# A change to a kernel

A Trainium2 kernel in raw Bass for eight cores. Each change is traced through the code before it is run; then its result is given, and at the end why.

## The inputs

From the reference program:

~~~python
kernel_name = 'mk_recurrent_d2_jaxref_r8_0f5d6e'
~~~

The reference program's inputs, by name, type and shape, before any split over the cores:

~~~text
L0_attn_x: float32 [2, 1024, 128]
L0_attn_w_qkv: float32 [384, 128]
L0_attn_w_out: float32 [128, 128]
L0_attn_b_out: float32 [128]
L0_ffn_gamma1: float32 [128]
L0_ffn_Wq: float32 [128, 128]
L0_ffn_bq: float32 [128]
L0_ffn_Wdown: float32 [128, 64]
L0_ffn_bdown: float32 [64]
L0_ffn_Wup: float32 [64, 256]
L0_ffn_bup: float32 [256]
L0_ffn_Wo: float32 [128, 128]
L0_ffn_bo: float32 [128]
L0_ffn_gamma2: float32 [128]
L0_ffn_Wg: float32 [128, 8]
L0_ffn_bg: float32 [8]
L0_ffn_We: float32 [8, 128, 128]
L1_attn_Wq: float32 [128, 128]
L1_attn_Aq: float32 [128, 8]
L1_attn_Bq: float32 [8, 128]
L1_attn_Wk: float32 [128, 128]
L1_attn_Ak: float32 [128, 8]
L1_attn_Bk: float32 [8, 128]
L1_attn_Wv: float32 [128, 128]
L1_attn_Av: float32 [128, 8]
L1_attn_Bv: float32 [8, 128]
L1_attn_Wp: float32 [128, 128]
L1_ffn_ln1_g: float32 [128]
L1_ffn_ln1_b: float32 [128]
L1_ffn_w1: float32 [512, 128]
L1_ffn_b1: float32 [512]
L1_ffn_ln2_g: float32 [512]
L1_ffn_ln2_b: float32 [512]
L1_ffn_w2: float32 [128, 512]
L1_ffn_b2: float32 [128]
~~~

## The kernel

This version passes the check below. Parts that the changes do not touch are left out, as marked.

~~~python
import concourse.bass as bass
from concourse import mybir
from contextlib import ExitStack
F32 = mybir.dt.float32
BF16 = mybir.dt.bfloat16
ALU = mybir.AluOpType
ACT = mybir.ActivationFunctionType
AX = mybir.AxisListType
NCORES = 8
B, N, D, H = 2, 1024, 128, 16
HD = D // H
P = 128
NT = N // P
PIECES = 2
QT = PIECES
TP = NT // PIECES
W = TP * P
SHARE = NCORES // B
L = 64
E = 8
HID = 512
HC = HID // P
R = 8
QUAD = 4
NQ = H // QUAD
OUT = HD + 1
BANK = 512
LIN = BANK // (D + H)
PARTS = 3
BLOCK = PARTS * HD
ROW_ALIBI = PARTS * BLOCK
ROW_MAX = ROW_ALIBI + PARTS
ROWS = ROW_MAX + 2 * PARTS
# ... lines 34 to 40 stand in the diff
LN_EPS = 1e-5
RMS_EPS = 1e-6
LOWEST = -3.0e38
ROUND = 1.5 * 2 ** 23
A_IDENT, A_LIN, A_WQ, A_MASK, A_PICK = 0, P, P + 3 * D, P + 4 * D, P + 4 * D + H
A_V = A_PICK + QUAD * OUT
V_G1, V_G2, V_BO, V_LN1G, V_LN1B, V_LN2G, V_LN2B = 0, 1, 2, 3, 4, 5, 5 + HC
V_COLS = 5 + 2 * HC
# ... lines 49 to 53 left out
M_IDENT, M_KQ, M_QK = 0, P, P + MASKED
M_COLS = M_QK + W
BIAS_ROWS = 32 * (PARTS - 1) + 1
def need(eng, sem, n):
    if n > 0:
        eng.wait_ge(sem, n)
def mixer_kernel(nc, a, out):
    with ExitStack() as c:
        def sb(name, shape, dt=F32):
            return c.enter_context(nc.sbuf_tensor(name, shape, dt))
# ... lines 64 to 73 left out
        cols = w_a[:, A_V:A_V + V_COLS]
# ... lines 75 to 84 left out
        pick = w_a[:, A_PICK:A_PICK + QUAD * OUT]
        masks = sb("masks", [P, M_COLS], BF16)
        ident_bf = masks[:, M_IDENT:M_IDENT + P]
        mask_kq = masks[:, M_KQ:M_KQ + MASKED]
        mask_qk = masks[:, M_QK:M_QK + W]
# ... lines 90 to 116 left out
        prod = sb("prod", [P, 2, 2, H * H * HD])
# ... lines 118 to 136 left out
        y_sb = sb("y_sb", [P, QT, D])
        gy = sb("gy", [P, QT, D])
        sgy = sb("sgy", [P, QT, D])
# ... lines 140 to 142 left out
        vr1 = sb("vr1", [P, QT])
        rln1 = sb("rln1", [P, QT])
        parts_q = sb("parts_q", [P, PARTS, QT * P], BF16)
        parts_k = sb("parts_k", [P, PIECES, PARTS, W], BF16)
        b_qkv = sb("b_qkv", [P, 3 * D + E])
        qa = sb("qa", [ROWS, QT, H, P], BF16)
        ka = sb("ka", [ROWS, PIECES, H, W], BF16)
        vg = sb("vg", [P, NT, H, 32])
        m = sb("m", [P, len(PASSES), H])
        mpart = sb("mpart", [P, 2, PARTS, OCT], BF16)
        mrest = sb("mrest", [P, 2, 2, OCT])
# ... lines 154 to 160 stand in the diff
        o_sb = sb("o_sb", [P, QT, D])
        asum = sb("asum", [P, 2])
        mean = sb("mean", [P, 2])
        inv = sb("inv", [P, 2])
# ... lines 165 to 167 left out
        be2_rep = sb("be2_rep", [P, HC, P])
        hst6 = sb("hst6", [P, QT, 6])
        hmv = sb("hmv", [P, QT, 2])
        hve = sb("hve", [P, QT])
# ... lines 172 to 179 stand in the diff
        p_B = psum("p_B", 1)
        p_F = psum("p_F", 1)
        p_C = psum("p_C", 1)
        p_M = psum("p_M", 2)
        p_X = psum("p_X", 1)
        p_S = psum("p_S", 2)
        t_o, t_x2, c_x2, c_g = (
            p_F[:, 0:P], p_F[:, P:2 * P], p_F[:, 2 * P:3 * P], p_F[:, 3 * P + 1:3 * P + 1 + E])
# ... lines 188 to 194 stand in the diff
        m_bank = (p_M[:, 0:BANK], p_M[:, BANK:2 * BANK])
        x_in = [sem(f"x_in{i}") for i in range(2)]
        wa_in, bq_in, lin_in, wb_in, wc_in, ops_in = sem("wa_in"), sem("bq_in"), sem("lin_in"), sem("wb_in"), sem("wc_in"), sem("ops_in")
# ... lines 198 to 207 left out
        projB, qkv_ok, p1_ok, s1_ok, mx_ok, sub_ok, exp_ok, sum_ok, rs_ok, p2_ok, or_ok, on_ok = (sem(n) for n in (
            "projB", "qkv_ok", "p1_ok", "s1_ok", "mx_ok", "sub_ok", "exp_ok", "sum_ok", "rs_ok", "p2_ok", "or_ok", "on_ok"))
# ... lines 210 to 218 left out
        stored_q = [sem(f"stored_q{i}") for i in range(QT)]
        stored_k = [sem(f"stored_k{i}") for i in range(PIECES)]
        rows_q = [sem(f"rows_q{i}") for i in range(QT)]
        rows_k = [[sem(f"rows_k{i}_{g}") for g in range(NQ)] for i in range(PIECES)]
# ... lines 223 to 226 left out
        m_in = [sem(f"m_in{i}") for i in range(UNITS // OCT)]
        e_ps, e_ok, pv_ps, o_evac, out_ps, rd_ok, o_norm = (sem(n) for n in (
            "e_ps", "e_ok", "pv_ps", "o_evac", "out_ps", "rd_ok", "o_norm"))
        mall_ok, fac_d, fac_ok, both_ok = sem("mall_ok"), sem("fac_d"), sem("fac_ok"), sem("both_ok")
# ... lines 231 to 233 left out
        EARLY, LATE, L1W, OPS = 3, 2, 3, 4 + TP
        STEPS = NT + 6
        GROUPS = [(0, 2), (2, NT)]
        T_GROUPS = [(0, 2), (2, TP), (TP, NT)]
        LIN_GROUPS = [(t, min(t + LIN, NT)) for t in range(0, NT, LIN)]
# ... lines 239 to 245 stand in the diff
        def stats_group(t):
            return 0 if t < GROUPS[0][1] else 1
        def t_group(t):
            return [t < hi for _, hi in T_GROUPS].index(True)
        def rows_at(t):
            return slice(t * P, (t + 1) * P)
        Q0, K0, Q1, K1 = range(2 * PIECES)
        def split_parts(n):
            return parts_q[:, :, rows_at(n // 2)] if n in (Q0, Q1) else parts_k[:, n // 2]
        def split_width(n):
            return P if n in (Q0, Q1) else W
        def split_bank(n):
            return (p_B if n == K1 else s_bank[1])[:, 0:split_width(n)]
        BANK_ORDER = []
        for u in range(UNITS):
            BANK_ORDER.append(("unit", u))
            if u > 0 and u % OCT == 0:
                BANK_ORDER.append(("maxima", u // OCT - 1))
        BANK_ORDER.append(("maxima", UNITS // OCT - 1))
        def unit_bank(u):
            return s_bank[BANK_ORDER.index(("unit", u)) % 2]
        def maxima_bank(oct_):
            return s_bank[BANK_ORDER.index(("maxima", oct_)) % 2][0:PARTS * OCT, 0:P // 2].bitcast(BF16)
        def wait_bank(eng, kind, i):
            k = BANK_ORDER.index((kind, i))
            if k >= 2:
                before, j = BANK_ORDER[k - 2]
                if before == "unit":
# ... lines 274 to 282 stand in the diff
            first = GROUPS[0][1]
            sp.dma_start(x_sb[:, 0:first, :], x_d[:, 0:first, :]).then_inc(x_in[0], 16)
            sp.dma_start(down[:], a["down"]).then_inc(wa_in, 16)
            sp.dma_start(x_sb[:, first:NT, :], x_d[:, first:NT, :]).then_inc(x_in[1], 16)
# ... lines 287 to 294 left out
            sp.dma_start(ident_bf, masks_d[:, 0:P]).then_inc(ops_in, 16)
            for k in range(TP):
                sp.dma_start(mask_kq[:, AT[k]:AT[k] + WIDTH[k]],
                             masks_d[:, P + k * P + FIRST_Q[k]:P + (k + 1) * P]).then_inc(ops_in, 16)
            sp.dma_start(mask_qk, masks_d[:, P + W:P + 2 * W]).then_inc(ops_in, 16)
            sp.dma_start(ka[ROW_ALIBI:ROWS], a["k_rows"].bitcast(BF16)).then_inc(ops_in, 16)
            sp.dma_start(qa[ROW_ALIBI:ROW_MAX].rearrange("r q h t -> r (q h t)"),
                         a["q_rows"].bitcast(BF16).rearrange("r h n -> r (h n)")).then_inc(ops_in, 16)
            def store_query(qt, part):
                sp.wait_ge((part1, part2, part3)[part], 2 * qt + 1)
                for copy in range(PARTS):
                    sp.dma_start(split_q[qt, part, copy], parts_q[:, part, rows_at(qt)]).then_inc(stored_q[qt], 16)
            def load_query(qt):
                sp.wait_ge(stored_q[qt], 16 * PARTS * PARTS)
                sp.dma_start(qa[0:ROW_ALIBI, qt].rearrange("r h t -> r (h t)"),
                             split_q[qt].rearrange("a c (d h) t -> (a c d) (h t)", d=HD)).then_inc(rows_q[qt], 16)
            def store_key(piece, part):
                sp.wait_ge((part1, part2, part3)[part], 2 * piece + 2)
                sp.dma_start(split_k[piece, part], parts_k[:, piece, part]).then_inc(stored_k[piece], 16)
            def load_key(piece, g):
                sp.wait_ge(stored_k[piece], 16 * PARTS)
                heads = slice(g * QUAD, (g + 1) * QUAD)
                src = split_k[piece].rearrange("a (d h) t -> (a d) h t", d=HD)[:, heads].rearrange("r h t -> r (h t)")
                for block in range(PARTS):
# ... lines 319 to 326 stand in the diff
                                 mrows[part * OCT:(part + 1) * OCT, oct_ % 2, :]).then_inc(m_in[oct_], 16)
            def store_output(qt):
                sp.wait_ge(y1_ok, qt + 1)
                sp.dma_start(out_t[:, qt, :], sgy[:, qt, :]).then_inc(out_done, 16)
            def all_stored():
                sp.wait_ge(out_done, 16 * QT)
            out_t = out.rearrange("(k p) d -> p k d", p=P)
            for part in range(PARTS):
                store_query(0, part)
            load_query(0)
            for part in range(PARTS):
                store_key(0, part)
            for g in range(NQ):
                load_key(0, g)
            for part in range(PARTS):
# ... lines 342 to 344 left out
            for part in range(PARTS):
                store_key(1, part)
            for g in range(NQ):
# ... lines 348 to 354 left out
        def _(v):
# ... lines 356 to 361 left out
            def statistics(group):
# ... lines 363 to 370 left out
                nc.vector.tensor_scalar(ve[:, lo:hi], mv[:, lo:hi, 1], LN_EPS, None, ALU.add).then_inc(ve_ok, 1)
                if group > 0:
                    nc.vector.tensor_scalar(nm[:, lo:hi], mv[:, lo:hi, 0], -1.0, None, ALU.mult).then_inc(nm_ok, 1)
# ... lines 374 to 421 left out
            def output_bias_parts():
# ... lines 423 to 425 left out
                for part in range(PARTS):
                    row = b_parts[32 * part:32 * part + 1]
# ... lines 428 to 432 left out
            def linear_quotients(group):
# ... lines 434 to 444 left out
                for j in range(n):
                    last = nc.vector.tensor_tensor(lin[:, b, j * D:(j + 1) * D].rearrange("p (h m) -> p h m", m=HD),
# ... lines 447 to 542 left out
            def ternary_weights():
# ... lines 544 to 546 left out
                for n in range(2):
                    nc.vector.tensor_scalar(w[n], w[n], inv[:, n:n + 1], ROUND, ALU.mult, ALU.add).then_inc(w1_v, 1)
# ... lines 549 to 551 left out
                for n in range(2):
                    nc.vector.tensor_scalar(w[n], w[n], 1.0, mean[:, n:n + 1], ALU.min, ALU.mult).then_inc(w1_v, 1)
            def ffn_bias(part):
                at, wide = (0, HID) if part == 0 else (HID, D)
                v.wait_ge(w1_ps, 3 + part)
                nc.vector.tensor_tensor(b_ffn[:, at:at + wide], p_X[:, 0:wide], b_ffn[:, at:at + wide], ALU.add).then_inc(w1_v, 1)
            def split_rest(n):
                v.wait_ge(part1, n + 1)
                nc.vector.tensor_tensor(split_bank(n), split_bank(n), split_parts(n)[:, 0], ALU.subtract).then_inc(rest_ok, 1)
            def split_last(n):
                parts = split_parts(n)
                v.wait_ge(part2, n + 1)
                nc.vector.tensor_tensor(parts[:, 2], split_bank(n), parts[:, 1], ALU.subtract).then_inc(part3, 1)
            def second_norm_factor():
                v.wait_ge(ve1_ok, TP + 1)
                nc.vector.reciprocal(vr1[:], ve1[:].rearrange("p (q t) -> p q t", t=TP)[:, :, 0]).then_inc(vr1_ok, 1)
                v.wait_ge(vr1_ok, 1)
                nc.vector.tensor_tensor(vr1[:], vr1[:], mv1[:].rearrange("p (q t) c -> p q t c", t=TP)[:, :, 0, 1], ALU.mult).then_inc(vr1_ok, 1)
                v.wait_ge(vr1_ok, 2)
                nc.vector.tensor_scalar(vr1[:], vr1[:], LN_EPS, None, ALU.add).then_inc(vr1_ok, 1)
            def hidden(qt):
                v.wait_ge(r_ln1, 1)
                v.wait_ge(ph_ok, qt + 1)
                v.wait_ge(w1_v, 11)
                v.wait_ge(so_ps, len(LIN_GROUPS))
                nc.vector.scalar_tensor_tensor(h[:, qt, :], p_X[:], rln1[:, qt:qt + 1],
                                               b_ffn[:, 0:HID], ALU.mult, ALU.add).then_inc(h_ok, 1)
            def hidden_statistics(qt):
                v.wait_ge(gelu_ok, qt + 1)
                nc.vector.bn_stats(hst6[:, qt, :], h[:, qt, :]).then_inc(hst, 1)
                v.wait_ge(hst, 3 * qt + 1)
                nc.vector.bn_aggr(hmv[:, qt, :], hst6[:, qt, :]).then_inc(hst, 1)
                v.wait_ge(hst, 3 * qt + 2)
                nc.vector.tensor_scalar(hve[:, qt:qt + 1], hmv[:, qt, 1:2], LN_EPS, None, ALU.add).then_inc(hst, 1)
            def keep_y():
                v.wait_ge(y_ps, 1)
                nc.vector.tensor_tensor(y_sb[:], p_X[:, 0:QT * D].rearrange("p (s d) -> p s d", d=D),
                                        b_ffn[:, HID:HID + D].unsqueeze(1).broadcast_to([P, QT, D]),
                                        ALU.add).then_inc(y_ok, 1)
            def silu_y():
# ... lines 592 to 602 stand in the diff
            def piece_factors():
                v.wait_ge(s_max, UNITS)
                nc.vector.tensor_tensor(m_all[:], m[:, 1, :], m[:, 2, :], ALU.max).then_inc(mall_ok, 1)
                v.wait_ge(mall_ok, 1)
# ... lines 607 to 631 stand in the diff
                v.wait_ge(gy_ok, 1)
                nc.vector.scalar_tensor_tensor(sgy[:, qt, :], p_B[:, 2 * P:3 * P], 0.5, gy[:, qt, :],
                                               ALU.mult, ALU.mult).then_inc(sgy_ok, 1)
                v.wait_ge(sgy_ok, qt + 1)
                nc.vector.tensor_tensor(sgy[:, qt, :], sgy[:, qt, :], x_sb[:, qt * TP, :], ALU.add).then_inc(y1_ok, 1)
# ... lines 637 to 652 left out
            for n in range(1, STEPS):
# ... lines 654 to 707 left out
                if n == 8:
                    split_rest(Q0)
# ... lines 710 to 714 left out
                    linear_quotients(1)
                if live(n - 5):
                    shift1(n - 5)
# ... lines 718 to 750 stand in the diff
        @block.tensor
        def _(pe):
            def fold_weights():
# ... lines 754 to 757 left out
                nc.tensor.matmul(p_F[:, 0:2 * D], b_down_rep[:], down[:, D:3 * D], start=True, stop=True).then_inc(prep_ps, 1)
            def transposes(group):
                need(pe, xT_ok, group)
# ... lines 761 to 767 left out
            def linear_projections(chunk):
                pe.wait_ge(xT_ok, chunk + 2)
                pe.wait_ge(lin_in, 16)
                need(pe, ql_ok, 2 * chunk)
                need(pe, vl_ok, chunk)
                nc.tensor.matmul(m_bank[0], w_a[:, A_LIN:A_LIN + D], xT[:, chunk * W:(chunk + 1) * W], start=True, stop=True).then_inc(lq_ps, 1)
                for j in range(TP):
                    last = nc.tensor.matmul(p_S[:, j * 2 * D:(j + 1) * 2 * D], xT[:, rows_at(chunk * TP + j)],
                                            w_a[:, A_LIN + D:A_LIN + 3 * D], start=True, stop=True)
                last.then_inc(lkv_ps, 1)
            def key_values(chunk):
                pe.wait_ge(ql_ok, 2 * chunk + 2)
                pe.wait_ge(vl_ok, chunk + 1)
                for t in range(chunk * TP, (chunk + 1) * TP):
                    last = nc.tensor.matmul(m_bank[1][:, 0:D + 1], kl[:, t, :], vl[:, t, :],
                                            start=(t == 0), stop=(t == NT - 1))
                if chunk == PIECES - 1:
                    last.then_inc(kv_ps, 1)
            def linear_numerators(group):
# ... lines 787 to 789 left out
                for t in range(lo, hi):
                    last = nc.tensor.matmul(s_bank[group % 2][:, (t - lo) * (D + H):(t - lo + 1) * (D + H)],
                                            ql_T[:, rows_at(t)], bdks[:], start=True, stop=True)
                last.then_inc(nd_ps, 1)
            def linear_transposes(group):
                lo, hi = LIN_GROUPS[group]
                pe.wait_ge(lin_ok, group + 1)
                for j in range(hi - lo):
                    last = nc.tensor.transpose(s_bank[group % 2][:, j * P:(j + 1) * P],
                                               lin[:, group % 2, j * D:(j + 1) * D], ident)
                last.then_inc(lin_T_ps, 1)
            def linear_output(group):
# ... lines 802 to 807 left out
                for j in range(hi - lo):
                    last = nc.tensor.matmul(s_bank[group % 2][:, j * D:(j + 1) * D], lin[:, group % 2, j * P:(j + 1) * P],
# ... lines 810 to 817 left out
            def layer1_weights():
# ... lines 819 to 824 left out
                for n in range(3):
                    last = nc.tensor.matmul(p_F[:, n * D:(n + 1) * D], lora[:, 0, n * D:(n + 1) * D],
# ... lines 827 to 843 left out
            def experts(t):
# ... lines 845 to 848 left out
                for k in range(2):
                    last = nc.tensor.matmul(m_bank[k], x2_T[:, t % 2, :],
# ... lines 851 to 855 left out
            def sum_scores(t, part):
# ... lines 857 to 859 left out
                for d in range(part * HD // 2, (part + 1) * HD // 2):
                    last = nc.tensor.matmul(c_sc.rearrange("p (h g) -> p h g", g=H), ident, products[:, d],
# ... lines 862 to 874 left out
            def project_queries(qt):
# ... lines 876 to 878 left out
                pe.wait_ge(x1T_ok, TP * qt + 1)
                nc.tensor.matmul(split_bank(2 * qt), w_c[:, C_QKV:C_QKV + D], x1T[:, rows_at(TP * qt)], start=True, stop=True).then_inc(kq_ps, 1)
            def project_keys(piece):
                pe.wait_ge(part3, 2 * piece + 1)
                need(pe, on_ok, NT if piece == 1 else 0)
                pe.wait_ge(x1T_ok, TP * (piece + 1))
                nc.tensor.matmul(split_bank(2 * piece + 1), w_c[:, C_QKV + D:C_QKV + 2 * D], x1T[:, piece * W:(piece + 1) * W],
                                 start=True, stop=True).then_inc(kq_ps, 1)
            def ffn_bias(part):
# ... lines 888 to 892 left out
                for k in range(HC):
                    last = nc.tensor.matmul(p_X[:, 0:D], be2_rep[:, k, :], w_c[:, C_W2 + k * D:C_W2 + (k + 1) * D],
                                            start=(k == 0), stop=(k == HC - 1))
                last.then_inc(w1_ps, 1)
            def hidden(qt):
                pe.wait_ge(w1_s, 5)
                pe.wait_ge(w1_v, 11)
                pe.wait_ge(vg_ok, NT)
                need(pe, h_ok, qt)
                nc.tensor.matmul(p_X[:], x1T[:, rows_at(TP * qt)], w1g[:], start=True, stop=True).then_inc(ph_ok, 1)
            def transpose_hidden(qt):
                pe.wait_ge(h_ok, QT)
                need(pe, hT_ok, qt)
                pe.wait_ge(hn_ok, qt + 1)
                for k in range(HC):
                    last = nc.tensor.transpose(p_X[:, k * P:(k + 1) * P], h[:, qt, k * P:(k + 1) * P], ident)
                last.then_inc(hn_T, 1)
            def second():
                pe.wait_ge(hT_ok, QT)
                for qt in range(QT):
                    for k in range(HC):
                        last = nc.tensor.matmul(p_X[:, qt * D:(qt + 1) * D], hT[:, qt, k * P:(k + 1) * P], w2g[:, k, :],
# ... lines 915 to 921 stand in the diff
                pe.wait_ge(ops_in, 16 * OPS)
                pe.wait_ge(so_ok, len(LIN_GROUPS))
                pe.wait_ge(part3, Q1 + 1)
                wait_bank(pe, "unit", u)
                nc.tensor.matmul(unit_bank(u), qa[0:ROW_MAX, qt, head], ka[0:ROW_MAX, piece, head, :],
                                 start=True, stop=True).then_inc(s_ps, 1)
            def transpose_maxima(oct_):
                pe.wait_ge(ops_in, 16 * OPS)
# ... lines 930 to 981 stand in the diff
                need(pe, of_ok, qt)
                nc.tensor.transpose(p_B[:, P:2 * P], o_sb[:, qt, :], ident).then_inc(of_ps, 1)
            def last_projection(qt):
                pe.wait_ge(of_ok, qt + 1)
                need(pe, sgy_ok, qt)
                nc.tensor.matmul(p_B[:, 2 * P:3 * P], of_T[:, qt, :], w_c[:, C_WP:C_WP + D], start=True, stop=True).then_inc(sp_ps, 1)
            def scores(lo, hi):
                for u in range(lo, hi):
                    unit_scores(u)
                    if u > 0 and u % OCT == 0:
                        transpose_maxima(u // OCT - 1)
# ... lines 993 to 1001 left out
            for n in range(1, STEPS):
# ... lines 1003 to 1056 left out
                    linear_numerators(1)
                if n == 4:
                    linear_transposes(0)
                if live(n - 3):
# ... lines 1061 to 1085 stand in the diff
            last_projection(1)
        @block.scalar
        def _(s):
            s.dma_start(w_a[:, A_WQ:A_COLS], a["w_a"][:, A_WQ:A_COLS]).then_inc(wa_in, 16)
# ... lines 1090 to 1100 left out
            def copy_xT(group):
                lo, hi = T_GROUPS[group]
                s.wait_ge(xs_T, hi)
                nc.scalar.copy(xT[:, lo * P:hi * P], p_X[:, 0:(hi - lo) * P]).then_inc(xT_ok, 1)
            def linear_exps(chunk):
# ... lines 1106 to 1108 left out
                nc.scalar.activation(mn[:, 0, :], m_bank[0], ACT.Relu, scale=-1.0).then_inc(mn_ok, 1)
# ... lines 1110 to 1112 left out
                nc.scalar.copy(vl[:, chunk * TP:(chunk + 1) * TP, 0:D], k_ps[:, :, 1, :]).then_inc(vl_ok, 1)
                s.wait_ge(mn_ok, 2 * chunk + 1)
                nc.scalar.activation(mn[:, 0, :], mn[:, 0, :], ACT.Exp, scale=-1.0).then_inc(ex_ok, 1)
                s.wait_ge(mn_ok, 2 * chunk + 2)
                nc.scalar.activation(mn[:, 1, :], mn[:, 1, :], ACT.Exp, scale=-1.0).then_inc(ex_ok, 1)
            def copy_linT(group):
                lo, hi = LIN_GROUPS[group]
                s.wait_ge(lin_T_ps, group + 1)
                nc.scalar.copy(lin[:, group % 2, 0:(hi - lo) * P], s_bank[group % 2][:, 0:(hi - lo) * P]).then_inc(linT_ok, 1)
# ... lines 1122 to 1126 left out
            def softmax_exp(t):
                s.wait_ge(sub_ok, t + 1)
                nc.scalar.activation(att[:, t % 2, :], att[:, t % 2, :], ACT.Exp).then_inc(exp_ok, 1)
# ... lines 1130 to 1143 left out
            def ffn_gains():
                nc.scalar.activation(w1g[:], w_c[:, C_W1:C_W1 + HID], ACT.Copy, scale=cols[:, V_LN1G:V_LN1G + 1]).then_inc(w1_s, 1)
                for k in range(HC):
                    last = nc.scalar.activation(w2g[:, k, :], w_c[:, C_W2 + k * D:C_W2 + (k + 1) * D], ACT.Copy,
# ... lines 1148 to 1157 left out
            def square_x2(t):
                s.wait_ge(x2_back, t + 1)
                s.wait_ge(set_ok, 6)
                nc.scalar.activation(sq[:], p_F[:, 2 * P:3 * P + 1], ACT.Square, accum_out=ss[:, t:t + 1]).then_inc(ss_ok, 1)
            def keep_x2(t):
                s.wait_ge(x2_back, t + 1)
                need(s, acc_ok, t - 1)
                nc.scalar.copy(em[:, t % 2, :, E], c_x2).then_inc(x2_ok, 1)
# ... lines 1166 to 1170 left out
            def weigh_experts(t):
# ... lines 1172 to 1174 left out
                for e in range(E):
                    last = nc.scalar.activation(em[:, t % 2, :, e], p_M[:, e * D:(e + 1) * D], ACT.Copy,
                                                scale=wg[:, t % 2, e:e + 1])
                last.then_inc(em_ok, 1)
# ... lines 1179 to 1182 left out
            def copy_x1T(t):
                s.wait_ge(xs1_T, t + 1)
                nc.scalar.copy(x1T[:, rows_at(t)], t_v).then_inc(x1T_ok, 1)
            def copy_values(t):
                s.wait_ge(v_ps, t + 1)
                s.wait_ge(set_vg, 2)
                nc.scalar.copy(vg[:, t, :, 0:HD], c_v.rearrange("p (h d) -> p h d", d=HD)).then_inc(vg_ok, 1)
            def first_part(n):
                s.wait_ge(kq_ps, n + 1)
                nc.scalar.copy(split_parts(n)[:, 0], split_bank(n)).then_inc(part1, 1)
            def second_part(n):
                s.wait_ge(rest_ok, n + 1)
                nc.scalar.copy(split_parts(n)[:, 1], split_bank(n)).then_inc(part2, 1)
            def copy_maxima(oct_):
                s.wait_ge(mT_ps, oct_ + 1)
                if oct_ >= 2:
                    s.wait_ge(m_in[oct_ - 2], 16 * PARTS)
                nc.scalar.copy(mrows[:, oct_ % 2, :], maxima_bank(oct_)).then_inc(mrow_ok, 1)
            def gelu(qt):
                s.wait_ge(h_ok, qt + 1)
                nc.scalar.activation(h[:, qt, :], h[:, qt, :], ACT.Gelu).then_inc(gelu_ok, 1)
            def copy_hT(qt):
                s.wait_ge(hn_T, qt + 1)
                nc.scalar.copy(hT[:, qt, :], p_X[:]).then_inc(hT_ok, 1)
# ... lines 1207 to 1222 stand in the diff
            def copy_of_T(qt):
                s.wait_ge(of_ps, qt + 1)
                nc.scalar.copy(of_T[:, qt, :], p_B[:, P:2 * P]).then_inc(of_ok, 1)
            for group, (lo, hi) in enumerate(T_GROUPS):
# ... lines 1227 to 1283 left out
                    copy_linT(2)
                if n == 6:
                    copy_linT(1)
# ... lines 1287 to 1311 stand in the diff
            nc.gpsimd.memset(vg[:], 0.0).then_inc(set_vg, 1)
            g.wait_ge(set_vg, 1)
            nc.gpsimd.memset(vg[:, :, :, HD:HD + 1], 1.0).then_inc(set_vg, 1)
            g.wait_ge(set_ok, 1)
            def inverse_deviation(group):
# ... lines 1317 to 1323 left out
                nc.gpsimd.tensor_tensor(nmr[:, lo:hi], nm[:, lo:hi], rstd[:, lo:hi], ALU.mult).then_inc(nmr_ok, 1)
# ... lines 1325 to 1328 left out
            def products_qk(t):
                g.wait_ge(qkv_ok, t + 1)
                need(g, s1_ok, t - 1)
                q = qkv[:, t % QKV_BUFS, 0:D].rearrange("p (h d) -> p h d", d=HD)
                k = qkv[:, t % QKV_BUFS, D:2 * D].rearrange("p (d g) -> p d g", d=HD)
                dst = prod[:, t % 2, 0, :].rearrange("p (h d g) -> p h d g", h=H, d=HD)
                for lo in (0, HD // 2):
                    d = slice(lo, lo + HD // 2)
                    nc.gpsimd.tensor_tensor(dst[:, :, d, :], q[:, :, d].unsqueeze(3).broadcast_to([P, H, HD // 2, H]),
                                            k[:, d, :].unsqueeze(1).broadcast_to([P, H, HD // 2, H]), ALU.mult).then_inc(p1_ok, 1)
            def products_av(t, part):
                g.wait_ge(exp_ok, t + 1)
                need(g, or_ok, 2 * (t - 1))
# ... lines 1342 to 1344 left out
                nc.gpsimd.tensor_tensor(prod[:, t % 2, 1, part * HALF:(part + 1) * HALF].rearrange("p (h d g) -> p h d g", g=H, d=HD),
                                        w.unsqueeze(2).broadcast_to([P, half_h, HD, H]),
                                        val.unsqueeze(1).broadcast_to([P, half_h, HD, H]), ALU.mult).then_inc(p2_ok, 1)
# ... lines 1348 to 1353 left out
            def root_second_norm():
                g.wait_ge(vr1_ok, 3)
                nc.gpsimd.tensor_tensor(rln1[:], vr1[:], half[:, 0:QT], ALU.pow).then_inc(r_ln1, 1)
            def root_hidden(qt):
                g.wait_ge(hst, 3 * qt + 3)
                nc.gpsimd.tensor_tensor(hrstd[:, qt:qt + 1], hve[:, qt:qt + 1], half[:, 0:1], ALU.pow).then_inc(r_h, 1)
            def minus_maxima(oct_):
                n, lo = oct_ * OCT // H, oct_ * OCT % H
                mp, rest = mpart[:, oct_ % 2], mrest[:, oct_ % 2]
                g.wait_ge(s_max, OCT * (oct_ + 1))
                need(g, mT_ps, oct_ - 1)
                nc.gpsimd.tensor_scalar(rest[:, 0], m[:, n, lo:lo + OCT], -1.0, None, ALU.mult).then_inc(mrest_ok, 1)
                g.wait_ge(mrest_ok, 4 * oct_ + 1)
                nc.gpsimd.tensor_copy(mp[:, 0], rest[:, 0]).then_inc(mrest_ok, 1)
                g.wait_ge(mrest_ok, 4 * oct_ + 2)
                nc.gpsimd.tensor_tensor(rest[:, 1], rest[:, 0], mp[:, 0], ALU.subtract).then_inc(mrest_ok, 1)
                g.wait_ge(mrest_ok, 4 * oct_ + 3)
                nc.gpsimd.tensor_copy(mp[:, 1], rest[:, 1]).then_inc(mrest_ok, 1)
                g.wait_ge(mrest_ok, 4 * oct_ + 4)
                nc.gpsimd.tensor_tensor(mp[:, 2], rest[:, 1], mp[:, 1], ALU.subtract).then_inc(mp_ok, 1)
            def normalise_hidden(qt):
                g.wait_ge(r_h, qt + 1)
                nc.gpsimd.tensor_scalar(h[:, qt, :], h[:, qt, :], hmv[:, qt, 0:1], hrstd[:, qt:qt + 1],
                                        ALU.subtract, ALU.mult).then_inc(hn_ok, 1)
# ... lines 1378 to 1389 left out
                    products_qk(n)
                if live(n - 3):
                    root_square(n - 3)
            root_second_norm()
            minus_maxima(0)
            minus_maxima(1)
            root_hidden(0)
            root_hidden(1)
            normalise_hidden(0)
            normalise_hidden(1)
            for oct_ in range(2, UNITS // OCT):
                minus_maxima(oct_)
def token_order(core):
    import numpy as np
    own = np.arange(N) % SHARE == core % SHARE
    pieces = [np.arange(N) // W == i for i in range(PIECES)]
    return np.concatenate([np.concatenate([np.flatnonzero(own & p), np.flatnonzero(~own & p)]) for p in pieces])
def constants(core):
# ... lines 1408 to 1419 left out
    for _ in range(PARTS):
        alibi.append(bf16(bias))
        bias = bias - value(alibi[-1])
    alibi = np.stack(alibi).reshape(PARTS, H, PIECES, W).transpose(0, 2, 1, 3)
    own_piece = np.eye(PIECES)[:, None, :, None, None]
    ones = bf16(np.broadcast_to(own_piece, (PIECES, PARTS, PIECES, H, W)).reshape(PIECES * PARTS, PIECES, H, W))
    hidden = np.where(keys[0:W][:, None] > by_tile[0][None, :], -1e30, 0.0)
# ... lines 1427 to 1432 left out
def shared(x):
# ... lines 1434 to 1437 left out
    head = np.arange(P) // HD
    mask = (head[:, None] == np.arange(H)[None, :]).astype(np.float32)
    pick = np.eye(P, dtype=np.float32).reshape(P, QUAD, 32)[:, :, 0:OUT].reshape(P, QUAD * OUT)
# ... lines 1441 to 1482 left out
~~~

## The check

Each version is built for the chip and then run in the instruction-level simulator with its race detector on. The run must end, and the outputs must be finite and agree with the reference within bounds. A version can fail by a data race, a semaphore race, a deadlock, NaN or inf, wrong values, a read of memory that it has not written, or a refusal by the build. The simulator fills memory that was never written with NaN and refuses most reads of bytes that still belong to an earlier tile.

## Change 1, to the kernel above

~~~diff
--- before.py
+++ after.py
@@ -34,7 +34,10 @@
 PASSES = [(0, 0, True), (1, 0, False), (1, 1, True)]
 UNITS = len(PASSES) * H
 OCT = 8
-FIRST_Q = [0] + [(j * P * SHARE // (SHARE - 1)) // SHARE // 2 * 2 for j in range(TP - 1)]
+OCTS = [(0, 0), (1, 0), (0, 8), (1, 8), (2, 0), (2, 8)]
+ITEMS = 2 * H + H
+QUADS = 2 * (H // 4)
+FIRST_Q = [0, 0] + [(P * SHARE // (SHARE - 1)) // SHARE // 2 * 2] * (TP - 2)
 WIDTH = [P - q for q in FIRST_Q]
 AT = [sum(WIDTH[:k]) for k in range(TP)]
 MASKED = sum(WIDTH)
@@ -154,7 +157,7 @@
         mrows = sb("mrows", [PARTS * OCT, 2, P], BF16)
         m_all = sb("m_all", [P, H])
         fac = sb("fac", [P, 2, H])
-        oT = sb("oT", [P, 2, P])
+        oT = sb("oT", [P, 2, QT * P])
         rd = sb("rd", [P, H])
         o_first = sb("o_first", [P, H, OUT])
         o_both = sb("o_both", [P, H, OUT])
@@ -172,8 +175,7 @@
         hrstd = sb("hrstd", [P, QT])
         thy = th
         of_T = sb("of_T", [P, QT, P])
-        pr = prod[:, 0].rearrange("p b n -> p (b n)").rearrange("p (s n) -> p s n", s=2 * QUAD)
-        masked = prod[:, 1, 0].rearrange("p (s n) -> p s n", n=W)
+        pr = prod[:].rearrange("p a b n -> p (a b n)").rearrange("p (s n) -> p s n", s=2 * QUAD)
         lin = mn
         h = mn
         hT = kl[:].rearrange("p k d -> p (k d)").rearrange("p (s n) -> p s n", s=QT)
@@ -188,7 +190,7 @@
         c_eps = p_F[:, 3 * P:3 * P + 1]
         c_sc = p_C[:, 0:H * H]
         c_acc = p_X[:, 2 * P:3 * P]
-        c_out = p_C[:, 0:H * OUT]
+        c_out = p_C[:, 0:len(PASSES) * H * OUT].rearrange("p (n c) -> p n c", n=len(PASSES))
         o_ps = p_B[:, 3 * D:4 * D]
         t_v, c_v = p_X[:, 0:P], p_X[:, P:2 * P]
         s_bank = (p_S[:, 0:BANK], p_S[:, BANK:2 * BANK])
@@ -239,7 +241,11 @@
         HALF = H * H * HD // 2
         AHEAD = {(11, 2): (0, 2), (12, 0): (2, 4), (12, 1): (4, 6), (12, 2): (6, 8), (13, 0): (8, 10), (13, 1): (10, 12), (13, 2): (12, 14)}
         FIRST_U = 14
-        FFN = 2
+        E_LAG = 8
+        VALUES_AT = {(2 * QUAD * q + 9 if q < NQ else 2 * H + QUAD * (q - NQ) + 5): q for q in range(QUADS)}
+        EVAC_AT = {e + 1: q for e, q in VALUES_AT.items()}
+        PICK_AT = {e + 3: q for e, q in VALUES_AT.items()}
+        END = max(PICK_AT) + 1
         block = c.enter_context(nc.Block())
         def live(t):
             return 0 <= t < NT
@@ -274,9 +280,19 @@
                     eng.wait_ge(s_max, j + 1)
                 else:
                     eng.wait_ge(mrow_ok, j + 1)
-        SPREAD = UNITS - H + QUAD
-        def e_bank(u):
-            return m_bank[u % 2] if u < SPREAD else (m_bank + s_bank)[u % 4]
+        def unit(u):
+            n, lo = OCTS[u // OCT]
+            return n, lo + u % OCT
+        SPREAD = ITEMS - 2 * QUAD
+        def e_bank(e):
+            return m_bank[e % 2] if e < SPREAD else (m_bank + s_bank)[e % 4]
+        def item_quad(e):
+            return e // (2 * QUAD) if e < 2 * H else (e - 2 * H) // QUAD + NQ
+        def item_slot(e):
+            return (e // 2 if e < 2 * H else e - 2 * H) % (2 * QUAD)
+        def item_view(tile, e):
+            cut = FIRST_Q[2 * (e % 2)]
+            return tile[:, 0:BANK].rearrange("p (k n) -> p k n", k=2)[:, :, cut:]
         @block.sync
         def _(sp):
             x_d = a["x"].rearrange("(k p) d -> p k d", p=P)
@@ -319,8 +335,9 @@
                     dst = ka[block * BLOCK:(block + 1) * BLOCK, piece, heads].rearrange("r h t -> r (h t)")
                     sp.dma_start(dst, src).then_inc(rows_k[piece][g], 16)
             def maxima_rows(oct_):
-                qt, piece, _ = PASSES[oct_ * OCT // H]
-                lo, row = oct_ * OCT % H, ROW_MAX + piece * PARTS
+                n, lo = OCTS[oct_]
+                qt, piece, _ = PASSES[n]
+                row = ROW_MAX + piece * PARTS
                 for part in range(PARTS):
                     sp.wait_ge(mrow_ok, oct_ + 1)
                     sp.dma_start(qa[row + part:row + part + 1, qt, lo:lo + OCT],
@@ -592,11 +609,11 @@
                 v.wait_ge(thy_ok, 1)
                 nc.vector.scalar_tensor_tensor(gy[:], thy[:], 1.0, y_sb[:], ALU.add, ALU.mult).then_inc(gy_ok, 1)
             def maximum(u):
-                n, dst = u // H, m[:, u // H, u % H:u % H + 1]
+                n, head = unit(u)
+                dst = m[:, n, head:head + 1]
                 v.wait_ge(s_ps, u + 1)
                 if PASSES[n][2]:
-                    v.wait_ge(s1_ok, NT)
-                    nc.vector.tensor_tensor_reduce(masked[:, u % 2, :], unit_bank(u), mask_qk, 1.0, LOWEST, ALU.add, ALU.max,
+                    nc.vector.tensor_tensor_reduce(unit_bank(u), unit_bank(u), mask_qk, 1.0, LOWEST, ALU.add, ALU.max,
                                                    dst).then_inc(s_max, 1)
                 else:
                     nc.vector.tensor_reduce(dst, unit_bank(u), AX.X, ALU.max).then_inc(s_max, 1)
@@ -607,25 +624,28 @@
                 nc.vector.tensor_tensor(fac[:], m[:, 1:3, :], m_all[:].unsqueeze(1).broadcast_to([P, 2, H]),
                                         ALU.subtract).then_inc(fac_d, 1)
             def divide(qt):
-                ot = c_out.rearrange("p (j r) -> p j r", r=OUT) if qt == 0 else o_both
+                ot = c_out[:, 0].rearrange("p (j r) -> p j r", r=OUT) if qt == 0 else o_both
                 if qt == 0:
                     v.wait_ge(out_ps, NQ)
                 else:
-                    v.wait_ge(both_ok, 3)
+                    v.wait_ge(both_ok, 4)
                 nc.vector.reciprocal(rd[:], ot[:, :, HD]).then_inc(rd_ok, 1)
                 v.wait_ge(rd_ok, qt + 1)
                 nc.vector.tensor_tensor(o_sb[:, qt, :].rearrange("p (j d) -> p j d", d=HD), ot[:, :, 0:HD],
                                         rd[:].unsqueeze(2).broadcast_to([P, H, HD]), ALU.mult).then_inc(o_norm, 1)
             def outputs(n):
-                ot = c_out.rearrange("p (j r) -> p j r", r=OUT)
-                v.wait_ge(out_ps, NQ * (n + 1))
+                ot = c_out[:, n].rearrange("p (j r) -> p j r", r=OUT)
+                v.wait_ge(out_ps, NQ * n)
+                f = [fac[:, k, :].unsqueeze(2).broadcast_to([P, H, OUT]) for k in range(2)]
+                if n == 1:
+                    nc.vector.tensor_copy(o_first[:], ot).then_inc(both_ok, 1)
+                    v.wait_ge(both_ok, 1)
+                    v.wait_ge(fac_ok, 1)
+                    nc.vector.tensor_tensor(o_first[:], o_first[:], f[0], ALU.mult).then_inc(both_ok, 1)
+                    return
                 v.wait_ge(fac_ok, 1)
-                f = fac[:, n - 1, :].unsqueeze(2).broadcast_to([P, H, OUT])
-                if n == 1:
-                    nc.vector.tensor_tensor(o_first[:], ot, f, ALU.mult).then_inc(both_ok, 1)
-                    return
-                nc.vector.tensor_tensor(o_both[:], ot, f, ALU.mult).then_inc(both_ok, 1)
-                v.wait_ge(both_ok, 2)
+                nc.vector.tensor_tensor(o_both[:], ot, f[1], ALU.mult).then_inc(both_ok, 1)
+                v.wait_ge(both_ok, 3)
                 nc.vector.tensor_tensor(o_both[:], o_both[:], o_first[:], ALU.add).then_inc(both_ok, 1)
             def last_x(qt):
                 v.wait_ge(sp_ps, qt + 1)
@@ -718,33 +738,30 @@
                 if n == 10:
                     second_norm_factor()
                 ahead(n, 2)
-            for e in range(UNITS + 12):
-                if e == 1:
-                    split_rest(K1)
-                if e == 3:
-                    split_last(K1)
-                if e == FFN + 2:
-                    hidden(0)
-                if e == FFN + 4:
-                    hidden(1)
-                if e == FFN + 7:
-                    hidden_statistics(0)
-                    hidden_statistics(1)
-                if e == FFN + 16:
-                    keep_y()
-                if e == FFN + 20:
-                    silu_y()
-                u = FIRST_U + e
+            for e in range(-E_LAG, END):
+                u = FIRST_U + E_LAG + e
                 if u < UNITS:
                     maxima(u, u + 1)
                 if u == UNITS:
                     piece_factors()
-                if e == 23:
+                if e == -E_LAG + 3:
+                    split_rest(K1)
+                if e == -E_LAG + 5:
+                    split_last(K1)
+                if e in (-E_LAG + 6, -E_LAG + 7):
+                    hidden(e + E_LAG - 6)
+                if e == 4:
+                    hidden_statistics(0)
+                    hidden_statistics(1)
+                if e == 14:
+                    keep_y()
+                if e == 18:
+                    silu_y()
+                if e == 2 * H + 6:
                     divide(0)
-                if e == 34:
+                    outputs(1)
+                if e == 2 * H + 12:
                     last_x(0)
-                if e == 42:
-                    outputs(1)
             outputs(2)
             divide(1)
             last_x(1)
@@ -915,7 +932,7 @@
                                                 start=(k == 0), stop=(k == HC - 1))
                 last.then_inc(y_ps, 1)
             def unit_scores(u):
-                n, head = u // H, u % H
+                n, head = unit(u)
                 qt, piece, causal = PASSES[n]
                 pe.wait_ge(rows_q[qt], 16)
                 pe.wait_ge(rows_k[piece][head // QUAD], 16 * PARTS)
@@ -930,52 +947,68 @@
                 pe.wait_ge(mp_ok, oct_ + 1)
                 wait_bank(pe, "maxima", oct_)
                 nc.tensor.transpose(maxima_bank(oct_), mpart[:, oct_ % 2].rearrange("p r j -> p (r j)"), ident_bf).then_inc(mT_ps, 1)
-            def unit_exponents(u):
-                n, head = u // H, u % H
-                qt, piece, causal = PASSES[n]
+            def item_exponents(e):
+                joint = e < 2 * H
+                head, piece = (e // 2, 0) if joint else (e - 2 * H, 1)
                 rows = ROW_MAX + PARTS * (1 + piece)
-                pe.wait_ge(m_in[u // OCT], 16 * PARTS)
-                if u < 2:
+                for oct_ in ([2 * (head // OCT), 2 * (head // OCT) + 1] if joint else [2 * QT + head // OCT]):
+                    pe.wait_ge(m_in[oct_], 16 * PARTS)
+                if e < 2:
                     pe.wait_ge(em_ok, NT)
-                elif u < SPREAD + 2:
-                    pe.wait_ge(e_ok, u - 1)
-                elif u < SPREAD + 4:
+                elif e < SPREAD + 2:
+                    pe.wait_ge(e_ok, e - 1)
+                elif e < SPREAD + 4:
                     pe.wait_ge(s_max, UNITS)
                     pe.wait_ge(mrow_ok, UNITS // OCT)
                 else:
-                    pe.wait_ge(e_ok, u - 3)
-                if causal:
-                    nc.tensor.matmul(e_bank(u)[:, 0:MASKED], ident_bf, mask_kq, start=True, stop=False)
+                    pe.wait_ge(e_ok, e - 3)
+                bank = e_bank(e)
+                if joint:
+                    chunks = (2 * (e % 2), 2 * (e % 2) + 1)
+                    cut = FIRST_Q[chunks[0]]
+                    for i, k in enumerate(chunks):
+                        nc.tensor.matmul(bank[:, i * QT * P:(i + 1) * QT * P].rearrange("p (q t) -> p q t", q=QT),
+                                         ka[0:rows, 0, head, k * P:(k + 1) * P], qa[0:rows, :, head, :],
+                                         start=i == 0, stop=False)
+                    cols = mask_kq[:, AT[chunks[0]]:AT[chunks[0]] + 2 * WIDTH[chunks[0]]].rearrange("p (k n) -> p k n", k=2)
+                    nc.tensor.matmul(bank.rearrange("p (k n) -> p k n", k=2)[:, :, cut:P], ident_bf, cols,
+                                     start=False, stop=True).then_inc(e_ps, 1)
+                    return
+                nc.tensor.matmul(bank[:, 0:MASKED], ident_bf, mask_kq, start=True, stop=False)
                 for k in range(TP):
-                    at, wide, first = (AT[k], WIDTH[k], FIRST_Q[k]) if causal else (k * P, P, 0)
-                    last = nc.tensor.matmul(e_bank(u)[:, at:at + wide], ka[0:rows, piece, head, k * P:(k + 1) * P],
-                                            qa[0:rows, qt, head, first:],
-                                            start=not causal, stop=not causal or k == TP - 1)
+                    last = nc.tensor.matmul(bank[:, AT[k]:AT[k] + WIDTH[k]], ka[0:rows, 1, head, k * P:(k + 1) * P],
+                                            qa[0:rows, 1, head, FIRST_Q[k]:], start=False, stop=k == TP - 1)
                 last.then_inc(e_ps, 1)
             def values(q):
-                n, g = q // NQ, q % NQ
-                qt, piece, causal = PASSES[n]
-                pe.wait_ge(e_ok, QUAD * (q + 1))
+                joint = q < NQ
+                piece, g = (0, q) if joint else (1, q - NQ)
+                pe.wait_ge(e_ok, 2 * QUAD * (q + 1) if joint else 2 * H + QUAD * (g + 1))
                 pe.wait_ge(vg_ok, NT if piece == 1 else TP)
                 pe.wait_ge(lg_ok, NT)
                 pe.wait_ge(x2_ok, NT)
                 need(pe, o_evac, q)
                 for k in range(TP):
-                    at, wide, first = (AT[k], WIDTH[k], FIRST_Q[k]) if causal else (k * P, P, 0)
+                    first = FIRST_Q[k]
                     for j in range(QUAD):
                         head = QUAD * g + j
-                        slot = (H * n + head) % (2 * QUAD)
-                        last = nc.tensor.matmul(p_F[32 * j:32 * (j + 1), first:P], vg[:, TP * piece + k, head, :],
-                                                pr[:, slot, at:at + wide], start=(k == 0), stop=(k == TP - 1))
+                        if joint:
+                            at, end = k * QT * P + first, QT * P
+                        else:
+                            at, end = AT[k], P
+                        last = nc.tensor.matmul(p_F[32 * j:32 * (j + 1), first:end], vg[:, TP * piece + k, head, :],
+                                                pr[:, head % (2 * QUAD), at:at + end - first], start=(k == 0), stop=(k == TP - 1))
                 last.then_inc(pv_ps, 1)
             def pick_outputs(q):
-                n, g = q // NQ, q % NQ
+                cols = slice(q % NQ * QUAD * OUT, (q % NQ + 1) * QUAD * OUT)
                 pe.wait_ge(o_evac, q + 1)
                 pe.wait_ge(sub_ok, NT)
-                need(pe, o_norm, 1 if n == 1 else 0)
-                need(pe, both_ok, 1 if n == 2 else 0)
-                nc.tensor.matmul(c_out[:, g * QUAD * OUT:(g + 1) * QUAD * OUT], oT[:, q % 2, :], pick,
-                                 start=True, stop=True).then_inc(out_ps, 1)
+                if q < NQ:
+                    nc.tensor.matmul(c_out[:, 0, cols], oT[:, q % 2, 0:P], pick, start=True, stop=True)
+                    nc.tensor.matmul(c_out[:, 1, cols], oT[:, q % 2, P:2 * P], pick, start=True, stop=True).then_inc(out_ps, 1)
+                    return
+                pe.wait_ge(o_norm, 1)
+                pe.wait_ge(both_ok, 1)
+                nc.tensor.matmul(c_out[:, 2, cols], oT[:, q % 2, 0:P], pick, start=True, stop=True).then_inc(out_ps, 1)
             def last_transpose(qt):
                 pe.wait_ge(o_norm, qt + 1)
                 pe.wait_ge(part3, K1 + 1)
@@ -1061,25 +1094,25 @@
                     back(n - 3)
                 ahead(n, 2)
             project_keys(1)
-            for e in range(UNITS + 12):
-                if e < UNITS:
-                    unit_exponents(e)
-                if e >= 5 and (e - 5) % QUAD == 0 and (e - 5) // QUAD < UNITS // QUAD:
-                    values((e - 5) // QUAD)
-                if e >= 9 and (e - 9) % QUAD == 0 and (e - 9) // QUAD < UNITS // QUAD:
-                    pick_outputs((e - 9) // QUAD)
-                u = FIRST_U + e
+            for e in range(-E_LAG, END):
+                if 0 <= e < ITEMS:
+                    item_exponents(e)
+                if e in VALUES_AT:
+                    values(VALUES_AT[e])
+                if e in PICK_AT:
+                    pick_outputs(PICK_AT[e])
+                u = FIRST_U + E_LAG + e
                 if u < UNITS:
                     scores(u, u + 1)
                 if u == UNITS:
                     transpose_maxima(UNITS // OCT - 1)
-                if e in (FFN, FFN + 2):
-                    hidden((e - FFN) // 2)
-                if e in (FFN + 11, FFN + 13):
-                    transpose_hidden((e - FFN - 11) // 2)
-                if e == FFN + 15:
+                if e in (-E_LAG + 5, -E_LAG + 6):
+                    hidden(e + E_LAG - 5)
+                if e in (8, 10):
+                    transpose_hidden((e - 8) // 2)
+                if e == 12:
                     second()
-                if e == 30:
+                if e == 2 * H + 9:
                     last_transpose(0)
                     last_projection(0)
             last_transpose(1)
@@ -1207,16 +1240,21 @@
             def y_tanh():
                 s.wait_ge(y_ok, 1)
                 nc.scalar.activation(thy[:], y_sb[:], ACT.Tanh, scale=0.5).then_inc(thy_ok, 1)
-            def exponential(u):
-                wide = MASKED if PASSES[u // H][2] else W
-                s.wait_ge(e_ps, u + 1)
-                s.wait_ge(or_ok, 2 * (NT - 1))
-                need(s, pv_ps, u // QUAD - 1)
-                nc.scalar.activation(pr[:, u % (2 * QUAD), 0:wide], e_bank(u)[:, 0:wide], ACT.Exp).then_inc(e_ok, 1)
+            def exponential(e):
+                s.wait_ge(e_ps, e + 1)
+                s.wait_ge(or_ok, 2 * (NT - 1) if item_slot(e) < QUAD else 2 * NT)
+                need(s, pv_ps, item_quad(e) - 1)
+                slot = pr[:, item_slot(e)]
+                if e < 2 * H:
+                    half_slot = slot[:, e % 2 * BANK:(e % 2 + 1) * BANK]
+                    nc.scalar.activation(item_view(half_slot, e), item_view(e_bank(e), e), ACT.Exp).then_inc(e_ok, 1)
+                    return
+                nc.scalar.activation(slot[:, 0:MASKED], e_bank(e)[:, 0:MASKED], ACT.Exp).then_inc(e_ok, 1)
             def evacuate(q):
+                wide = QT * P if q < NQ else P
                 s.wait_ge(pv_ps, q + 1)
                 need(s, out_ps, q - 1)
-                nc.scalar.copy(oT[:, q % 2, :], p_F[:, 0:P]).then_inc(o_evac, 1)
+                nc.scalar.copy(oT[:, q % 2, 0:wide], p_F[:, 0:wide]).then_inc(o_evac, 1)
             def piece_factors():
                 s.wait_ge(fac_d, 1)
                 nc.scalar.activation(fac[:], fac[:], ACT.Exp).then_inc(fac_ok, 1)
@@ -1287,25 +1325,25 @@
             ffn_gains()
             first_part(K1)
             second_part(K1)
-            for e in range(UNITS + 12):
-                if e == FFN + 5:
+            for e in range(-E_LAG, END):
+                if e == -1:
                     gelu(0)
                     gelu(1)
-                u = FIRST_U + e
+                u = FIRST_U + E_LAG + e
                 if u <= UNITS and u % OCT == 0:
                     copy_maxima(u // OCT - 1)
-                if e < UNITS:
+                if 0 <= e < ITEMS:
                     exponential(e)
-                if e >= 6 and (e - 6) % QUAD == 0 and (e - 6) // QUAD < UNITS // QUAD:
-                    evacuate((e - 6) // QUAD)
-                if e in (FFN + 12, FFN + 14):
-                    copy_hT((e - FFN - 12) // 2)
-                if e == FFN + 17:
+                if e in EVAC_AT:
+                    evacuate(EVAC_AT[e])
+                if e in (9, 11):
+                    copy_hT((e - 9) // 2)
+                if e == 15:
                     y_tanh()
-                if e == 30:
+                if e == 2 * H + 8:
+                    piece_factors()
+                if e == 2 * H + 9:
                     copy_of_T(0)
-                if e == 40:
-                    piece_factors()
             copy_of_T(1)
         @block.gpsimd
         def _(g):
~~~

### Trace

Step 1. The diff in order.
- Constants: `OCTS`, `ITEMS`=48, `QUADS`=8; `FIRST_Q` becomes [0,0,42,42].
- Buffers: `oT` widens to 256 columns; `pr` now spans all of `prod`; `masked` is removed.
- PSUM views: `c_out` becomes three 144-column groups in `p_C`.
- Schedule constants: `E_LAG`, `VALUES_AT`, `EVAC_AT`, `PICK_AT`, `END`.
- Helpers: `unit(u)`, `e_bank` on items, `item_quad`, `item_slot`, `item_view`.
- sync: `maxima_rows` takes pass and head from `OCTS`.
- vector: `maximum` uses `unit(u)` and writes the masked sum in place in PSUM; `divide` and `outputs` change; new loop.
- tensor: `unit_scores` uses `unit`; `item_exponents`, `values`, `pick_outputs` and the loop change.
- scalar: `exponential`, `evacuate` and the loop change.
- gpsimd: no hunk.

Step 2. Shapes. 128*4//3 = 170, 170//4 = 42, so `WIDTH` = [128,128,86,86], `AT` = [0,128,256,342], `MASKED` = 428, inside one 512-column bank. The joint mask slice takes 2*128 or 2*86 columns, `AT[2]` = 256 to 428, and the destination `[:, :, cut:P]` is 2 by 128 or 2 by 86. They agree.

Step 3. Does the joint item accumulate properly? For e=0 the chunks are 0 and 1. The first matmul has `start=i == 0`, columns 0:256; the second has start False on 256:512. The Trainium skill's PSUM page says that a first matmul clears the bits of the whole 2 KiB bank, so the second overwrites and the mask matmul then adds. The bank holds one open group in those quadrants, so nothing else is disturbed.

Step 4. `prod` per partition is 2*2*2048 = 8192 floats, giving eight slots of 1024, and a joint head needs 1024. Is a slot taken while old products live? Slots 0 to 3 are `prod[:, 0]`, guarded by `or_ok` 14; slots 4 to 7 are `prod[:, 1]`, guarded by `or_ok` 16. The earlier `masked` reuse and its `s1_ok` wait leave together, since the result now goes to the unit's own bank. That destination is fp32 PSUM with only one PSUM input (`mask_qk` is SBUF), which the PSUM page allows.

Step 5. `e_bank`: e=39 uses `m_bank[1]`, e=40 and 41 use `m_bank` 0 and 1 and wait `e_ok` 39 and 40, which covers items 38 and 39. Items 42 and 43 move to `s_bank` after `s_max` 48 and `mrow_ok` 6. Items 44 on wait `e_ok` e-3. Reuse is ordered.

Step 6. Could the outputs deadlock? Picks 0 to 3 fall at e = 12, 20, 28, 36; pick 4 at e = 40 waits `o_norm` 1 and `both_ok` 1. The vector engine at e = 38 runs `divide(0)` (`out_ps` 4) and then the copy that makes `both_ok` 1 before its `fac_ok` wait. `fac_ok` comes from scalar at e = 40, which needs item 40's `e_ps`, issued on PE before pick 4. No cycle appears. The final `both_ok` counts are 1 copy, 2 scaled, 3 scaled second, 4 sum, matching `wait_ge(both_ok, 4)`.

Step 7. Now the unit order. `unit(8)` gives `OCTS[1]` = (1, 0), so units 8 to 15 write `m[:, 1, 0:8]`. `unit(16)` gives (0, 8), so units 16 to 23 write `m[:, 0, 8:16]`. Units 0 to 7 write `m[:, 0, 0:8]`. Who reads `m`? `piece_factors` reads passes 1 and 2 after all 48 units, which closes. The other reader is gpsimd's `minus_maxima`, which the diff does not alter:
`n, lo = oct_ * OCT // H, oct_ * OCT % H`
and then
`nc.gpsimd.tensor_scalar(rest[:, 0], m[:, n, lo:lo + OCT], -1.0, ...)` after `g.wait_ge(s_max, OCT * (oct_ + 1))`.

For oct 0: n=0, lo=0, written by units 0 to 7, correct. For oct 1: n = 8//16 = 0, lo = 8, so it reads `m[:, 0, 8:16]` after `s_max` 16. Those columns belong to units 16 to 23 under the new order.

Step 8. Could some schedule delay that read until those units are done? `BANK_ORDER` around there is u15, u16, maxima 1, u17, u18. Unit 18 stands two places after maxima 1, so its `wait_bank` is `eng.wait_ge(mrow_ok, j + 1)` with j=1, that is `mrow_ok` 2. That comes from `copy_maxima(1)`, behind `mT_ps` 2, behind `mp_ok` 2, which is the end of `minus_maxima(1)` itself. So units 18 to 23 cannot run before the read: `m[:, 0, 10:16]` is unwritten on every schedule. No printed line initialises `m`; a memset in the left-out lines is not visible.

Units 16 and 17 are not held by `mrow_ok` 2: u16 waits on u14 and u17 on u16. Their writes of columns 8 and 9 are unordered with the same gpsimd read, so a data race also exists on those two columns.

Step 9. What follows if both went unnoticed? The never-written values are NaN, enter `mpart`, the transpose, `mrows`, and by `maxima_rows(1)` row `ROW_MAX` of `qa[:, 1, 0:8]`, since `OCTS[1]` sends oct 1 to pass 1. Joint items of heads 0 to 7 would then be NaN. Oct 2 has the same disagreement with finite data: gpsimd takes `m[:, 1, 0:8]`, while the DMA files it under pass 0, heads 8 to 15. Oct 3 reads `m[:, 1, 8:16]` and agrees.

Step 10. Weighing. The tensor, vector and sync sides moved to `OCTS`, while `minus_maxima` stayed with the old order. The first event that is certain on every schedule is the gpsimd read of `m[:, 0, 10:16]` before any write. The race with units 16 and 17 sits beside it and might be reported in its place; NaN downstream is the consequence. The forecast is a failure by a read of never-written memory.

Verdict before the run: it reads memory that it has not written, or goes out of bounds (chance of passing: 3 in 100).

### Result

The version read memory that it had not written, or went out of bounds.

~~~text
RuntimeError: Attempt to read data for sbuf tensor m (id: 79) accessed memory that's uninitialized
~~~

## Trying a fix

Steps 7 and 8 found it: the uninitialized `m` is `m[:, 0, 10:16]`, read by `minus_maxima(1)`. It must index by `OCTS`. The changed schedule also needs `minus_maxima(2)` before `root_hidden(0)`: PE awaits `mp_ok` 3 before unit 25, vector awaits that before `hidden_statistics(0)`.

~~~diff
--- before.py
+++ after.py
@@ -1397,5 +1397,5 @@
                 nc.gpsimd.tensor_tensor(hrstd[:, qt:qt + 1], hve[:, qt:qt + 1], half[:, 0:1], ALU.pow).then_inc(r_h, 1)
             def minus_maxima(oct_):
-                n, lo = oct_ * OCT // H, oct_ * OCT % H
+                n, lo = OCTS[oct_]
                 mp, rest = mpart[:, oct_ % 2], mrest[:, oct_ % 2]
                 g.wait_ge(s_max, OCT * (oct_ + 1))
@@ -1432,9 +1432,10 @@
             minus_maxima(0)
             minus_maxima(1)
+            minus_maxima(2)
             root_hidden(0)
             root_hidden(1)
             normalise_hidden(0)
             normalise_hidden(1)
-            for oct_ in range(2, UNITS // OCT):
+            for oct_ in range(3, UNITS // OCT):
                 minus_maxima(oct_)
 def token_order(core):
~~~

Each octet now reads the eight columns that its own `s_max` count covers, and the DMA files them under the same pass. Octet 2 needs only `s_max` 24, reached at vector e = 1, so `hidden_statistics` at e = 4 no longer closes a cycle. Octet 3 needs `s_max` 32, after the normalisations can finish. The remaining risk is the left-out sync order and earlier readers of `p_F`; both are likely sound. Chance of passing: 82 in 100.

The patched version passed the check.

The run confirms that the three edits together pass; it tests none alone and was not on a chip. The patch cures the fault: `OCTS` now feeds reader and writers. In the cause, "`m[:, 0, 10:16]`" is too narrow: column 9 is certainly unwritten too, since unit 17 follows `transpose_maxima(1)` on PE. Moving `minus_maxima(2)` gives up its place behind both normalisations, nothing of the change. The forecast's "likely sound" guessed at left-out lines.

## Why change 1 failed

The deciding rule is in the code: a count on `s_max` covers the columns of the units whose maxima are finished, so the reader must map an octet to columns as the writers do. Before the change both sides used the old order, and oct 1 had its writers before `s_max` 16. The lines that read `m` in `minus_maxima` had no other protection.

The second fault, which no run showed by itself, has its rule in the in-order queues: Pool work that feeds `mp_ok` 3 must not stand behind a wait that needs unit 25's maximum. `root_hidden(0)` waits on `hst`, and the vector engine reaches `hidden_statistics` at e = 4 only after that maximum. Before the change the vector engine called it at e = 9, after unit 22's maximum and before unit 23's, so it needed neither unit 24 nor `transpose_maxima(2)`.

By the code, a chip would use whatever those columns held, then hang.

The trace in hindsight. The forecast and its cause were right; steps 7 and 8 decided it. Step 8 rightly says that `mrow_ok` 2 does not hold unit 17, but it is false in "Their writes of columns 8 and 9 are unordered": PE's queue puts unit 17 behind `transpose_maxima(1)`, waiting for `mp_ok` 2. Only column 8 can race, not "two columns" (step 10 repeats the error in "The race with units 16 and 17"), and seven columns (9:16) are certainly unwritten, not only `m[:, 0, 10:16]`. Indexing by `OCTS` removes that race as well.

Step 6 checked only the outputs and missed the cycle through `root_hidden(0)` and unit 25, which the patched version also breaks. The hidden initialisation of `m`, left open in step 8, is settled by the message: none covered all the bytes read. Step 4's slot reuse rests partly on left-out `or_ok` increments. Step 9 overstates in "Joint items of heads 0 to 7 would then be NaN": head 0 takes the racing column 8, so only heads 1 to 7 are certain, and only in their columns of query tile 1.

To carry over. When a change reorders units, check every engine that maps a unit or octet number to a buffer slice, including those without a hunk. Then retrace in-order queues for waits that the new schedule places ahead of the work they need.
